# A change to a kernel

A Trainium2 kernel in raw Bass. Each change is traced through the code before it is run; then its result is given, and at the end why.

## The inputs

From the reference program:

~~~python
kernel_name = 'mk_sandwich_d2_jaxref_r8_d1d54d'
~~~

The reference program's inputs, by name, type and shape:

~~~text
L0_attn_x: float32 [2, 512, 512]
L0_attn_w_qkv: float32 [1536, 512]
L0_attn_w_o: float32 [512, 1024]
L0_attn_qc1_w: float32 [1024, 64, 3]
L0_attn_qc1_b: float32 [1024]
L0_attn_qc2_w: float32 [1024, 1024, 3]
L0_attn_qc2_b: float32 [1024]
L0_attn_kc1_w: float32 [256, 64, 3]
L0_attn_kc1_b: float32 [256]
L0_attn_kc2_w: float32 [256, 256, 3]
L0_attn_kc2_b: float32 [256]
L0_attn_key_temp: float32 [1]
L0_ffn_gate_w: int32 [1376, 512]
L0_ffn_gate_s: float32 [1376, 1]
L0_ffn_up_w: int32 [1376, 512]
L0_ffn_up_s: float32 [1376, 1]
L0_ffn_down_w: int32 [512, 1376]
L0_ffn_down_s: float32 [512, 1]
L1_attn_in_proj_w: float32 [18560, 512]
L1_attn_conv_w: float32 [10240, 1, 4]
L1_attn_conv_b: float32 [10240]
L1_attn_dt_bias: float32 [128]
L1_attn_A_log: float32 [128]
L1_attn_D: float32 [128]
L1_attn_norm_w: float32 [8192]
L1_attn_out_proj_w: float32 [512, 8192]
L1_ffn_up: float32 [16, 32, 128]
L1_ffn_down: float32 [16, 128, 32]
L1_ffn_perm: int32 [512]
~~~

## The kernel

This version passes the check below. Parts that the changes do not touch are left out, as marked.

~~~python
from contextlib import ExitStack
import concourse.bass as bass
from concourse import mybir
ALU = mybir.AluOpType
ACT = mybir.ActivationFunctionType
AX = mybir.AxisListType
F32 = mybir.dt.float32
F32R = mybir.dt.float32r
BF16 = mybir.dt.bfloat16
I32 = mybir.dt.int32
P = 128
B, S, D = 2, 512, 512
NT = B * S // P
ZB = S // P
KD = D // P
BANK = 512
LN_EPS = 1e-5
H0, KV0, HD = 16, 4, 64
LAT, KVD = H0 * HD, KV0 * HD
QT, KVT = LAT // P, KVD // P
TAPS = 3
PADT = TAPS - 1
HF = BANK // HD
# ... lines 24 to 41 left out
        self.ps = ctx.enter_context(nc.psum_tensor("ps", [P, 8, BANK], F32))
        self.x = keep("x", [P, NT, D])
        self.ident = keep("ident", [P, P])
        self.half = keep("half", [P, P])
# ... lines 46 to 50 left out
    def sem(self, name):
        self.sems.append(self.nc.alloc_semaphore(name))
        return self.sems[-1]
# ... lines 54 to 67 left out
    for n, (a_hi, a_lo, b_hi, b_lo) in enumerate(terms):
        pe.matmul(out, a_hi, b_hi, start=(n == 0), stop=False)
        pe.matmul(out, a_hi, b_lo, start=False, stop=False)
        last = pe.matmul(out, a_lo, b_hi, start=False, stop=(n == len(terms) - 1))
    return last
def norm_vector(dve, core, s, normed, x_loaded=None, low=None):
# ... lines 74 to 100 left out
def norm_tensor(pe, core, s, normed, low_done=None):
# ... lines 102 to 109 left out
def norm_scalar(act, core, s, xt_of):
    for t in range(NT):
        act.wait_ge(s.turned, t + 1)
        act.activation(xt_of(t), core.ps[:, t % 2, :].rearrange("p (k n) -> p k n", k=KD), ACT.Copy).then_inc(s.xt, 1)
# ... lines 114 to 121 left out
def add_vector(dve, core, s, t, src, scaled):
    dve.bn_stats(core.stats[:, t, :], src).then_inc(s.stats, 1)
# ... lines 124 to 126 left out
    dve.tensor_scalar(core.vare[:, t:t + 1], core.mv[:, t, 1:2], LN_EPS, None, ALU.add).then_inc(s.vare, 1)
# ... lines 128 to 130 left out
    dve.tensor_scalar(scaled[:, t % 2, :], src, core.mv[:, t, 0:1], core.rstd[:, t:t + 1],
                      ALU.subtract, ALU.mult).then_inc(s.scaled, 1)
def add_pool(pool, core, s, t, scaled, at=None):
    at = t if at is None else at
    pool.wait_ge(s.vare, t + 1)
    pool.tensor_tensor(core.rstd[:, t:t + 1], core.vare[:, t:t + 1], core.half[:, 0:1], ALU.pow).then_inc(s.rstd, 1)
    pool.wait_ge(s.scaled, t + 1)
    pool.tensor_tensor(core.x[:, at, :], core.x[:, at, :], scaled[:, t % 2, :], ALU.add).then_inc(s.added, 1)
# ... lines 139 to 146 stand in the diff
        q_tok = keep("q_tok", [P, NT, H0, HD])
        k_tok = keep("k_tok", [P, NT, KV0, HD])
        v_tok = keep("v_tok", [P, NT, KVD])
        neg = keep("neg", [P, P])
# ... lines 151 to 160 stand in the diff
            q_flat = q_tok[:, :, :, :].rearrange("p t h d -> p (t h d)")
            xt = q_flat[:, 0:XTN].rearrange("p (k b n) -> p k b n", k=KD, b=B)
            w1 = q_flat[:, XTN:XTN + NA * TAPS * P].rearrange("p (m t o) -> p m t o", m=NA, t=TAPS)
# ... lines 164 to 166 left out
            wqkv = eb("wqkv", [P, KD, LAT + 2 * KVD])
            b1 = eb("b1", [P, NA])
            pre = eb("pre", [P, 2, B, PADT + S])
            normed = k_tok[:, 0:4, :, :].rearrange("p (i t) h d -> p i (t h d)", i=2)
# ... lines 171 to 177 stand in the diff
            wo_loaded = core.sem("a_wo_loaded")
            ln = NormSems(core, "a")
            pads_zero = core.sem("a_pads_zero")
# ... lines 181 to 185 left out
            c1_done = core.sem("a_c1_done")
            v_ready = core.sem("a_v_ready")
            v_done = core.sem("a_v_done")
            with nc.Block() as blk:
                @blk.sync
                def _(sp):
                    sp.dma_start(core.ident[:, :], c_ident).then_inc(ident_loaded, 16)
                    for i in range(NT // 2):
                        sp.dma_start(x[:, 2 * i:2 * i + 2, :],
                                     x_in[2 * i * P:(2 * i + 2) * P, :].rearrange("(t p) d -> p t d", p=P)).then_inc(x_loaded[i], 16)
                    sp.dma_start(wqkv[:, :, :], w_qkv.rearrange("(k p) o -> p k o", p=P)).then_inc(wqkv_loaded, 16)
                    sp.dma_start(b1[:, :], b_c1).then_inc(b1_loaded, 16)
# ... lines 198 to 204 stand in the diff
                @blk.gpsimd
                def _(pool):
# ... lines 207 to 213 stand in the diff
                @blk.vector
                def _(dve):
                    norm_vector(dve, core, ln, normed, x_loaded)
                    for m in range(NA):
                        which, first = (0, m == 0) if m < QT else (1, m == QT)
                        dve.wait_ge(pre_done, 2 * (m + 1))
                        acc = head_sum[:, which, :, :]
                        src = pre[:, m % 2, :, PADT:]
                        if first:
                            dve.tensor_copy(acc, src).then_inc(summed, 1)
                        else:
                            dve.wait_ge(summed, m)
                            dve.tensor_tensor(acc, acc, src, ALU.add).then_inc(summed, 1)
                    for t in range(NT):
                        dve.wait_ge(v_ready, t + 1)
                        dve.tensor_copy(v_tok[:, t, :], ps[:, 6 + t % 2, 0:KVD]).then_inc(v_done, 1)
                @blk.scalar
                def _(act):
# ... lines 232 to 242 stand in the diff
                            if m >= 2 and b == 0:
                                act.wait_ge(c1_ready, 2 * (m - 1))
                                act.wait_ge(summed, m - 1)
                            act.activation(pre[:, m % 2, b, PADT:], ps[:, (2 * m + b) % 4, :], ACT.Copy).then_inc(pre_done, 1)
# ... lines 247 to 250 left out
                def _(pe):
# ... lines 252 to 255 left out
                    pe.wait_ge(pads_zero, 4)
                    def conv1(m):
                        for b in range(B):
                            pe.wait_ge(pre_done, 2 * m + b + 1)
                            if m >= 1:
                                pe.wait_ge(c1_done, 2 * (m - 1) + b + 1)
# ... lines 262 to 277 left out
                    for t in range(NT):
                        b, z = divmod(t, ZB)
                        if t >= 2:
                            pe.wait_ge(v_done, t - 1)
                        for back in range(2):
                            for k in range(KD):
                                last = pe.matmul(ps[:, 6 + t % 2, back * P:(back + 1) * P],
                                                 xt[:, k, b, 1 - back + z * P:1 - back + (z + 1) * P],
                                                 wqkv[:, k, LAT + KVD + back * P:LAT + KVD + (back + 1) * P],
                                                 start=(k == 0), stop=(k == KD - 1))
# ... lines 288 to 310 stand in the diff
            ssc_done = core.sem("a_ssc_done")
            rn_done = core.sem("a_rn_done")
            rnt_done = core.sem("a_rnt_done")
# ... lines 314 to 425 stand in the diff
            GQ = H0 // KV0
            wo = sb("wo", [P, QT, D])
            k_twice = sb("k_twice", [P, NT, KV0, 2, HD])
            qt = sb("qt", [P, QT, B * S])
            kt = sb("kt", [P, KV0, B * S])
# ... lines 431 to 446 left out
            pt_ready = core.sem("a_pt_ready")
            pt_done = core.sem("a_pt_done")
# ... lines 449 to 454 stand in the diff
            NU = len(units)
            tiles_before = [0]
            for b, z, kv in units:
                tiles_before.append(tiles_before[-1] + z + 1)
            order = [b * ZB + z for b, z, kv in units if kv == 0]
            PV_BANK, OUT_BANK = 6, 7
            NW = QT // KV0
            LAG = 3
            with nc.Block() as blk:
# ... lines 464 to 469 stand in the diff
                        for j in range(TURNS):
                            n = t * TURNS + j
                            if n == TURNS - 1:
# ... lines 473 to 475 left out
                            for i in range(4):
                                if j < TURNS - 1:
                                    src = q_tok[:, t, 8 * j + 2 * i:8 * j + 2 * i + 2, :].rearrange("p h d -> p (h d)")
                                else:
                                    src = k_twice[:, t, i, :, :].rearrange("p e d -> p (e d)")
                                last = pe.transpose(ps[:, n % 4, i * P:(i + 1) * P], src, core.ident[:, :])
                            last.then_inc(turn_ready, 1)
                    pe.wait_ge(turn_done, NT * TURNS)
                    def scores(u):
                        b, z, kv = units[u]
                        wide = (z + 1) * P
                        for i in range(GQ):
                            h = kv * GQ + i
                            at = slice((h % 2) * HD, (h % 2 + 1) * HD)
                            if u >= 1:
                                pe.wait_ge(exp_done, (u - 1) * GQ + i + 1)
                            pe.matmul(ps[:, i, 0:wide], qt[at, h // 2, b * S + z * P:b * S + (z + 1) * P],
                                      kt[at, kv, b * S:b * S + wide], start=True, stop=True).then_inc(sc_ready, 1)
                    def turn(u):
# ... lines 495 to 515 left out
                    def project(n):
                        j, part = divmod(n, KV0)
                        t = order[j]
                        if part == 0:
                            pe.wait_ge(ot_done, 2 * KV0 * (j + 1))
# ... lines 521 to 529 left out
                    for u in range(NU + KV0 + LAG):
# ... lines 531 to 534 left out
                        if u >= KV0 + LAG:
                            project(u - KV0 - LAG)
                        if 1 <= u < NU + 1:
                            turn(u - 1)
                @blk.scalar
                def _(act):
# ... lines 541 to 547 stand in the diff
                        if u < NU:
                            b, z, kv = units[u]
                            wide = (z + 1) * P
                            for i in range(GQ):
# ... lines 552 to 556 left out
                                act.activation(prob[:, u % 2, i, 0:wide], ps[:, i, 0:wide], ACT.Exp,
                                               bias=nmax[:, u % 2, i:i + 1],
                                               accum_out=psum_row[:, u % 2, i:i + 1]).then_inc(exp_done, 1)
                        if u >= 1:
                            for k in range(units[u - 1][1] + 1):
# ... lines 562 to 565 left out
                                act.activation(prob_t[:, (u - 1) % 2, k, :, :],
                                               ps[:, 4 + n % 2, :].rearrange("p (i n) -> p i n", i=GQ), ACT.Copy).then_inc(pt_done, 1)
                @blk.vector
                def _(dve):
                    def top(u, i):
                        b, z, kv = units[u]
                        n = u * GQ + i
                        own = ps[:, i, z * P:(z + 1) * P]
# ... lines 574 to 594 left out
                    def add(j):
# ... lines 596 to 598 left out
                    for e in range(2):
                        dve.tensor_copy(k_twice[:, :, :, e, :], k_tok[:, :, :, :]).then_inc(twice_done, 1)
# ... lines 601 to 613 left out
                def _(pool):
                    for u in range(NU + KV0 + LAG):
                        if u < NU:
                            b, z, kv = units[u]
                            for i in range(GQ):
                                pool.wait_ge(rsum_done, u * GQ + i + 1)
                                p = prob[:, u % 2, i, 0:(z + 1) * P]
                                pool.tensor_tensor(p, p, rsum[:, u % 2, i:i + 1].to_broadcast([P, (z + 1) * P]),
# ... lines 622 to 627 stand in the diff
    with ExitStack() as inner:
        def sb(name, shape, dt=F32):
            return inner.enter_context(nc.sbuf_tensor(name, shape, dt))
        RING = 3
# ... lines 632 to 637 left out
        w_lo = sb("f_w_lo", [P, RING, 2, KD, P], F32R)
        wd_lo = sb("f_wd_lo", [P, FT, D], F32R)
        w_hi = sb("f_w_hi", [P, RING, 2, KD, P], F32R)
# ... lines 641 to 651 left out
        wd_loaded, scales_loaded, w_high, w_low, wd_high, wd_low = (core.sem("f_" + n) for n in (
# ... lines 653 to 658 left out
        with nc.Block() as blk:
            @blk.sync
            def _(sp):
# ... lines 662 to 674 left out
            def _(dve):
# ... lines 676 to 711 left out
            def _(pool):
                norm_pool(pool, core, ln)
                for t in range(NT):
                    add_pool(pool, core, ad, t, scaled)
            @blk.scalar
            def _(act):
# ... lines 718 to 742 left out
            def _(pe):
                norm_tensor(pe, core, ln, normed, xt_lo_done)
                pe.wait_ge(xt_lo_done, NT)
                for n in range(FT * B):
# ... lines 747 to 752 left out
                    cols = slice(b * S, (b + 1) * S)
# ... lines 754 to 766 left out
def state_space(core, w_conv_in, w_gate_in, w_dt, w_out1, chan_wb, dt_bias, a_log, norm_w, c_keep):
    nc, ps, x = core.nc, core.ps, core.x
# ... lines 769 to 773 left out
    with ExitStack() as outer:
# ... lines 775 to 781 left out
        with ExitStack() as inner:
            def sb(name, shape, dt=F32):
                return inner.enter_context(nc.sbuf_tensor(name, shape, dt))
# ... lines 785 to 825 left out
            with nc.Block() as blk:
# ... lines 827 to 844 left out
                def _(pool):
                    pool.memset(ones[:, :], 1.0).then_inc(ones_set, 1)
                    norm_pool(pool, core, ln)
# ... lines 848 to 895 left out
                def _(dve):
# ... lines 897 to 912 left out
                    TERMS = 6
# ... lines 914 to 955 left out
        with ExitStack() as inner:
            def sb(name, shape, dt=F32):
                return inner.enter_context(nc.sbuf_tensor(name, shape, dt))
            RING, MIXES, GATES, YS = 4, 6, 5, 3
# ... lines 960 to 1157 left out
                def turn(bb, i):
                    wait(pe, "feat_done", g, bb, i + 3)
                    if i == 0:
                        wait(pe, "cb_done", g, bb, 1)
                    else:
                        wait(pe, "state_done", g, bb, 2 * i)
                    for z in range(ZB):
                        last = pe.transpose(ps[:, SPARE_C, cols(z)], feat[:, i % RING, cols(z)], core.ident[:, :])
                    last.then_inc(s["hst_ready"], 1)
# ... lines 1167 to 1443 left out
                def square(bb, i):
                    wait(pool, "y_done", g, bb, i + 1)
                    if i == 0:
                        wait(pool, "sum_ready", g, bb, 0)
                    to = sq_sum[:, :] if i == 0 else sq[:, i % 2, :]
                    pool.tensor_tensor(to, y[:, y_at(g, bb, i), :], y[:, y_at(g, bb, i), :], ALU.mult).then_inc(s["sq_done"], 1)
                    if i >= 1:
                        wait(pool, "sq_done", g, bb, i + 1)
                        wait(pool, "sq_added", g, bb, i - 1)
                        pool.tensor_tensor(sq_sum[:, :], sq_sum[:, :], sq[:, i % 2, :], ALU.add).then_inc(s["sq_added"], 1)
# ... lines 1454 to 1487 left out
                def _(sp):
                    sp.dma_start(keep_ls[:, :], c_keep).then_inc(s["const_loaded"], 16)
                    groups(sp, loads)
                @blk.tensor
                def _(pe):
                    pe.wait_ge(s["ones_set"], 1)
                    groups(pe, on_tensor)
                @blk.scalar
                def _(act):
                    groups(act, on_scalar)
                @blk.vector
                def _(dve):
                    dve.wait_ge(s["const_loaded"], 16)
                    groups(dve, on_vector)
                @blk.gpsimd
                def _(pool):
                    pool.memset(ones[:, :], 1.0).then_inc(s["ones_set"], 1)
                    pool.memset(acc[:, :, :], 0.0).then_inc(s["acc_zero"], 1)
                    groups(pool, on_pool)
# ... lines 1507 to 1513 left out
                def _(sp):
                    sp.dma_start(x_old[:, :, :], x_saved).then_inc(x_back, 16)
# ... lines 1516 to 1533 left out
                def _(pool):
                    pool.wait_ge(ad.vare, 1)
                    pool.tensor_tensor(core.rstd[:, :], core.vare[:, :], core.half[:, 0:NT], ALU.pow).then_inc(ad.rstd, 1)
                    pool.wait_ge(x_back, 16)
                    for t in range(1, NT, 2):
                        pool.wait_ge(ad.scaled, t + 1)
                        pool.tensor_tensor(x[:, t, :], x_old[:, t, :], scaled[:, t, :], ALU.add).then_inc(ad.added, 1)
def head_mlp(core, w_up2, w_down2, perm, c_iota, out):
    nc, ps, x = core.nc, core.ps, core.x
# ... lines 1543 to 1545 left out
        def sb(name, shape, dt=F32):
            return inner.enter_context(nc.sbuf_tensor(name, shape, dt))
# ... lines 1548 to 1633 left out
                def measure(t):
                    dve.wait_ge(y_ready, t + 1)
                    dve.bn_stats(core.stats[:, t, :], ps[:, y_bank(t), :]).then_inc(ad.stats, 1)
                    dve.wait_ge(ad.stats, t + 1)
                    dve.bn_aggr(core.mv[:, t, :], core.stats[:, t, :]).then_inc(ad.aggr, 1)
                    dve.wait_ge(ad.aggr, t + 1)
                    dve.tensor_scalar(core.vare[:, t:t + 1], core.mv[:, t, 1:2], LN_EPS, None, ALU.add).then_inc(ad.vare, 1)
                def scale(t):
                    dve.wait_ge(ad.rstd, t + 1)
                    if t >= 2 and t - 2 not in LATE_OWN:
                        dve.wait_ge(ad.added, t - 2 - own_before(t - 2) + 1)
                    if t >= 2 and t - 2 in LATE_OWN:
                        dve.wait_ge(sum_own, own_before(t - 2) + 1)
                    dve.tensor_scalar(scaled[:, t % 2, :], ps[:, y_bank(t), :], core.mv[:, t, 0:1], core.rstd[:, t:t + 1],
                                      ALU.subtract, ALU.mult).then_inc(ad.scaled, 1)
                    if t in LATE_OWN:
                        dve.wait_ge(ad.scaled, t + 1)
                        dve.tensor_tensor(x[:, t, :], x[:, t, :], scaled[:, t % 2, :], ALU.add).then_inc(sum_own, 1)
# ... lines 1652 to 1678 left out
            def _(pool):
                norm_pool(pool, core, ln)
                for t in range(NT + 1):
                    if t < NT:
                        pool.wait_ge(ad.vare, t + 1)
                        pool.tensor_tensor(core.rstd[:, t:t + 1], core.vare[:, t:t + 1], core.half[:, 0:1],
                                           ALU.pow).then_inc(ad.rstd, 1)
                    if t >= 1 and t - 1 not in LATE_OWN:
                        pool.wait_ge(ad.scaled, t)
                        pool.tensor_tensor(x[:, t - 1, :], x[:, t - 1, :], scaled[:, (t - 1) % 2, :], ALU.add).then_inc(ad.added, 1)
# ... lines 1689 to 1715 left out
                def turn(t):
                    pe.wait_ge(ln.normed, t + 1)
                    if t >= 2:
                        pe.wait_ge(xt_lo_done, t - 1 if t <= HALF else t)
                    for k in range(KD):
                        last = pe.transpose(ps[:, turn_bank(t), k * P:(k + 1) * P], normed[:, t % 2, k * P:(k + 1) * P],
                                            core.ident[:, :])
                    last.then_inc(ln.turned, 1)
# ... lines 1724 to 1796 left out
    for name, src, tiles in (("w_c1q", "L0_attn_qc1_w", QT), ("w_c1k", "L0_attn_kc1_w", KVT)):
# ... lines 1798 to 1854 left out
        core = Core(nc, ctx)
# ... lines 1856 to 1877 left out
~~~

## The check

Each version is built for the chip and then run in the instruction-level simulator with its race detector on. The run must end, and the outputs must be finite and agree with the reference within bounds. A version can fail by a data race, a semaphore race, a deadlock, NaN or inf, wrong values, a read of memory that it has not written, or a refusal by the build. The simulator fills memory that was never written with NaN and refuses most reads of bytes that still belong to an earlier tile.

## Change 1, to the kernel above

~~~diff
--- before.py
+++ after.py
@@ -139,8 +139,9 @@
 def attention(core, x_in, w_qkv, w_o, w_c1q, w_c1k, b_c1, w_c2q, w_c2k, b_c2q, b_c2k, key_temp,
               c_ident, c_neg, c_sel, c_cos, c_sin):
     nc, ps, x = core.nc, core.ps, core.x
-    QCHUNKS = QT
     NA = QT + KVT
+    RAWS, WS, PAIRS, JT = 2, 3, S // 2, NT // 2
+    NI = 4 * QT
     with ExitStack() as outer:
         def keep(name, shape, dt=F32):
             return outer.enter_context(nc.sbuf_tensor(name, shape, dt))
@@ -151,10 +152,10 @@
         with ExitStack() as inner:
             def sb(name, shape, dt=F32):
                 return inner.enter_context(nc.sbuf_tensor(name, shape, dt))
-            q1 = sb("q1", [P, QT, B, PADT + S])
+            q1 = sb("q1", [P, QT, B, 2, 1 + S // 2])
             k1 = sb("k1", [P, KVT, B, PADT + S])
             head_sum = sb("head_sum", [P, 2, B, S])
-            w2 = sb("w2", [P, QCHUNKS, TAPS, BANK])
+            w2 = sb("w2", [P, RAWS, TAPS, BANK])
             w2k = sb("w2k", [P, KVT, TAPS, KVD])
             sel = sb("sel", [P, BANK + KVD])
             XTN = KD * B * (1 + S)
@@ -171,7 +172,7 @@
             x_loaded = [core.sem(f"a_x_loaded{i}") for i in range(NT // 2)]
             wqkv_loaded = core.sem("a_wqkv_loaded")
             w1_loaded = core.sem("a_w1_loaded")
-            w2_loaded = [core.sem(f"a_w2_loaded{c}") for c in range(QCHUNKS)]
+            w2_loaded = [core.sem(f"a_w2_loaded{i}") for i in range(RAWS)]
             small_loaded = core.sem("a_small_loaded")
             ident_loaded = core.sem("a_ident_loaded")
             b1_loaded = core.sem("a_b1_loaded")
@@ -198,7 +199,7 @@
                     sp.dma_start(w1[:, 0:QT, :, :], w_c1q.rearrange("m p t o -> p m t o")).then_inc(w1_loaded, 16)
                     sp.dma_start(w1[:, QT:NA, :, :], w_c1k.rearrange("m p t o -> p m t o")).then_inc(w1_loaded, 16)
                     sp.dma_start(sel[:, :], c_sel).then_inc(small_loaded, 16)
-                    for c in range(QCHUNKS):
+                    for c in range(RAWS):
                         sp.dma_start(w2[:, c, :, :], w_c2q[0, :, c * TAPS:(c + 1) * TAPS, :]).then_inc(w2_loaded[c], 16)
                     sp.dma_start(w2k[:, :, :, :], w_c2k.rearrange("k p t o -> p k t o")).then_inc(small_loaded, 16)
                     sp.dma_start(neg[:, :], c_neg).then_inc(small_loaded, 16)
@@ -207,7 +208,7 @@
                     pool.memset(core.half[:, :], -0.5).then_inc(half_set, 1)
                     pool.memset(xt[:, :, :, 0:1], 0.0).then_inc(pads_zero, 1)
                     pool.memset(pre[:, :, :, 0:PADT], 0.0).then_inc(pads_zero, 1)
-                    pool.memset(q1[:, :, :, 0:PADT], 0.0).then_inc(pads_zero, 1)
+                    pool.memset(q1[:, :, :, :, 0:1], 0.0).then_inc(pads_zero, 1)
                     pool.memset(k1[:, :, :, 0:PADT], 0.0).then_inc(pads_zero, 1)
                     pool.wait_ge(half_set, 1)
                     norm_pool(pool, core, ln)
@@ -232,11 +233,14 @@
                     norm_scalar(act, core, ln, lambda t: xt[:, :, t // ZB, 1 + (t % ZB) * P:1 + (t % ZB + 1) * P])
                     act.wait_ge(b1_loaded, 16)
                     def store_conv1(m):
-                        dst = q1[:, m] if m < QT else k1[:, m - QT]
                         for b in range(B):
                             act.wait_ge(c1_ready, 2 * m + b + 1)
-                            act.activation(dst[:, b, PADT:], ps[:, 4 + b, :], ACT.Identity,
-                                           bias=b1[:, m:m + 1]).then_inc(c1_done, 1)
+                            if m < QT:
+                                act.activation(q1[:, m, b, :, 1:], ps[:, 4 + b, :].rearrange("p (j e) -> p e j", e=2),
+                                               ACT.Identity, bias=b1[:, m:m + 1]).then_inc(c1_done, 1)
+                            else:
+                                act.activation(k1[:, m - QT, b, PADT:], ps[:, 4 + b, :], ACT.Identity,
+                                               bias=b1[:, m:m + 1]).then_inc(c1_done, 1)
                     for m in range(NA):
                         for b in range(B):
                             act.wait_ge(pre_ready, 2 * m + b + 1)
@@ -288,23 +292,33 @@
                         last.then_inc(v_ready, 1)
                     conv1(NA - 1)
             early.close()
-            cos = sb("cos", [P, ZB, HD // 2])
-            sin = sb("sin", [P, ZB, HD // 2])
+            cos = sb("cos", [P, 2, ZB, HD // 2])
+            sin = sb("sin", [P, 2, ZB, HD // 2])
             bq = sb("bq", [P, LAT])
             bk = sb("bk", [P, KVD])
             temp = sb("temp", [P, 1])
-            raw = sb("raw", [P, 2, HF, HD])
-            sq = sb("sq", [P, 2, HF, HD])
+            t_hi = sb("t_hi", [P, WS, 2, B, PAIRS], F32R)
+            t_lo = sb("t_lo", [P, WS, 2, B, PAIRS], F32R)
+            w_hi = sb("w_hi", [P, WS, 2, BANK], F32R)
+            w_lo = sb("w_lo", [P, WS, 2, BANK], F32R)
+            raw = sb("raw", [P, 2, KV0, HD])
+            sq = sb("sq", [P, HF, HD])
             unit = sb("unit", [P, 2, HF, HD])
-            rot = sb("rot", [P, 2, 4, HF, HD // 2])
-            ss = sb("ss", [P, 2, HF])
-            ssc = sb("ssc", [P, 2, HF])
-            rn = sb("rn", [P, 2, HF])
-            rnt = sb("rnt", [P, 2, HF])
+            rot = sb("rot", [P, 4, HF, HD // 2])
+            ss = sb("ss", [P, HF])
+            ssc = sb("ssc", [P, HF])
+            rn = sb("rn", [P, HF])
+            rnt = sb("rnt", [P, HF])
+            x_flat = x[:, :, :].rearrange("p t d -> p (t d)")
+            ends = x_flat[:, 0:2 * BANK].rearrange("p (i n) -> p i n", i=2)
+            mixed = x_flat[:, 2 * BANK:6 * BANK].rearrange("p (i k n) -> p i k n", i=2, k=2)
+            t_raw = x_flat[:, 6 * BANK:8 * BANK].rearrange("p (k b n) -> p k b n", k=2, b=B)
             rope_loaded = core.sem("a_rope_loaded")
-            w2b_loaded = [core.sem(f"a_w2b_loaded{c}") for c in range(QCHUNKS)]
+            bias_twice = core.sem("a_bias_twice")
+            ends_done, mixed_done, w_high, w_low, t_one, t_two, t_high, t_low, item_done, pass_ready, early_done, part_done, final_done = (
+                core.sem("a_" + name) for name in ("ends_done", "mixed_done", "w_high", "w_low", "t_one", "t_two", "t_high", "t_low",
+                                                   "item_done", "pass_ready", "early_done", "part_done", "final_done"))
             c2_ready = core.sem("a_c2_ready")
-            chunk_read = core.sem("a_chunk_read")
             raw_done = core.sem("a_raw_done")
             sq_done = core.sem("a_sq_done")
             ss_done = core.sem("a_ss_done")
@@ -314,112 +328,277 @@
             unit_done = core.sem("a_unit_done")
             rot_done = core.sem("a_rot_done")
             rope_done = core.sem("a_rope_done")
-            units = [("k", 0, t) for t in range(NT)] + [("q", n, t) for n in range(2) for t in range(NT)]
+            NK = NT
+            units = [("k", 0, t, 0) for t in range(NT)] + [("q", n, j, e) for n in range(2) for j in range(JT) for e in range(2)]
+            INNER = 2 * QT
+            def inner_item(r):
+                return r < INNER
+            def tile_of(j, e):
+                return j // 2 * ZB + j % 2 * 2 + e
+            def part(n, j, e):
+                return q_tok[:, tile_of(j, e), n * HF:(n + 1) * HF, :].rearrange("p h d -> p (h d)")
+            def pass_of(r):
+                return r // QT, r // QT % 2, r % QT
+            def wait_pass(eng, p, j):
+                if p < 2 and j == JT - 1:
+                    eng.wait_ge(item_done, (p + 1) * QT)
+                else:
+                    eng.wait_ge(pass_ready, (JT - 1) * min(p, 2) + JT * max(p - 2, 0) + j + 1)
+            START = 2
+            ROPE_AT = {0: 3 * QT + 2, 1: 4 * QT + 2}
+            def schedule(prepare, rope_k, evict, rope_q):
+                for r in range(START):
+                    prepare(r)
+                rope_k()
+                for r in range(START, 5 * QT + 3):
+                    if r < NI:
+                        prepare(r)
+                    if r % QT == 1 and r > QT:
+                        evict(r // QT - 1)
+                    for n, at in ROPE_AT.items():
+                        if at <= r <= at + QT:
+                            rope_q(n * 2 * JT + r - at, r - at < QT)
             with nc.Block() as blk:
                 @blk.sync
                 def _(sp):
-                    sp.dma_start(cos[:, :, :], c_cos.rearrange("(z p) j -> p z j", p=P)).then_inc(rope_loaded, 16)
-                    sp.dma_start(sin[:, :, :], c_sin.rearrange("(z p) j -> p z j", p=P)).then_inc(rope_loaded, 16)
+                    with nc.allow_non_contiguous_dma(reason="rope tables, once"):
+                        for table, src in ((cos, c_cos), (sin, c_sin)):
+                            sp.dma_start(table[:, 0, :, :], src.rearrange("(z p) j -> p z j", p=P)).then_inc(rope_loaded, 16)
+                            sp.dma_start(table[:, 1, :, :].rearrange("p (z e) j -> p z (e j)", e=2),
+                                         src.rearrange("(z p e) j -> p z (e j)", p=P, e=2)).then_inc(rope_loaded, 16)
                     sp.dma_start(bk[:, :], b_c2k.partition_broadcast(P)).then_inc(rope_loaded, 16)
                     sp.dma_start(bq[:, :], b_c2q.partition_broadcast(P)).then_inc(rope_loaded, 16)
                     sp.dma_start(temp[:, :], key_temp.partition_broadcast(P)).then_inc(rope_loaded, 16)
-                    for c in range(QCHUNKS):
-                        sp.wait_ge(chunk_read, c + 1)
-                        sp.dma_start(w2[:, c, :, :], w_c2q[1, :, c * TAPS:(c + 1) * TAPS, :]).then_inc(w2b_loaded[c], 16)
+                    for r in range(RAWS, NI):
+                        p, n, c = pass_of(r)
+                        if inner_item(r - RAWS):
+                            sp.wait_ge(mixed_done, 2 * (r - RAWS + 1))
+                        else:
+                            sp.wait_ge(w_low, r - RAWS + 1)
+                        taps = w_c2q[n, :, c * TAPS:(c + 1) * TAPS, :]
+                        if inner_item(r):
+                            sp.dma_start(w2[:, r % RAWS, :, :], taps).then_inc(w2_loaded[r % RAWS], 16)
+                        else:
+                            sp.dma_start(w2[:, r % RAWS, 0:TAPS:2, :], taps[:, 0:TAPS:2, :]).then_inc(w2_loaded[r % RAWS], 16)
                 @blk.tensor
                 def _(pe):
                     pe.wait_ge(small_loaded, 48)
-                    for u, (kind, n, t) in enumerate(units):
-                        b, z = divmod(t, ZB)
+                    for u in range(NK):
+                        b, z = divmod(u, ZB)
                         if u >= 4:
                             pe.wait_ge(raw_done, u - 3)
-                        bank = u % 4
-                        src, tiles, wide = (k1, KVT, KVD) if kind == "k" else (q1, QT, BANK)
-                        dst = ps[:, bank, 0:wide]
-                        for c in range(tiles):
-                            if kind == "q" and t == 0:
-                                pe.wait_ge((w2_loaded, w2b_loaded)[n][c], 16)
+                        dst = ps[:, u % 4, 0:KVD]
+                        for c in range(KVT):
                             for tap in range(TAPS):
-                                w = w2k[:, c, tap, :] if kind == "k" else w2[:, c, tap, :]
-                                mm = pe.matmul(dst, src[:, c, b, z * P + tap:(z + 1) * P + tap], w,
-                                               start=(c == 0 and tap == 0), stop=False)
-                            if kind == "q" and n == 0 and t == NT - 1:
-                                mm.then_inc(chunk_read, 1)
-                        other = head_sum[:, 1 if kind == "q" else 0, b, z * P:(z + 1) * P]
-                        pe.matmul(dst, other, sel[:, BANK:] if kind == "k" else sel[:, 0:BANK],
+                                pe.matmul(dst, k1[:, c, b, z * P + tap:(z + 1) * P + tap], w2k[:, c, tap, :],
+                                          start=(c == 0 and tap == 0), stop=False)
+                        pe.matmul(dst, head_sum[:, 0, b, z * P:(z + 1) * P], sel[:, BANK:],
                                   start=False, stop=True).then_inc(c2_ready, 1)
+                    for r in range(NI):
+                        p, n, c = pass_of(r)
+                        closing = not inner_item(r)
+                        pe.wait_ge(w_low, r + 1)
+                        pe.wait_ge(t_low, r + 1)
+                        for j in range(JT):
+                            b, half = divmod(j, 2)
+                            cols = slice(half * P, (half + 1) * P)
+                            if c == 0 and p == 0 and j == 0:
+                                pe.wait_ge(raw_done, NK)
+                            if c == 0 and 1 <= p <= 2:
+                                pe.wait_ge(part_done, 2 * (JT * (p - 1) + j + 1))
+                            if c == 0 and p == 3:
+                                pe.wait_ge(final_done, 2 * (j + 1))
+                            for kind in range(2):
+                                dst = ps[:, 2 * j + kind, :]
+                                a_hi, a_lo = t_hi[:, r % WS, kind, b, cols], t_lo[:, r % WS, kind, b, cols]
+                                pe.matmul(dst, a_hi, w_hi[:, r % WS, kind, :], start=(c == 0), stop=False)
+                                pe.matmul(dst, a_hi, w_lo[:, r % WS, kind, :], start=False, stop=False)
+                                last = pe.matmul(dst, a_lo, w_hi[:, r % WS, kind, :], start=False,
+                                                 stop=(c == QT - 1 and not closing))
+                            if j == JT - 1:
+                                last.then_inc(item_done, 1)
+                            elif c == QT - 1 and not closing:
+                                last.then_inc(pass_ready, 1)
+                            if c == QT - 1 and closing:
+                                for e in range(2):
+                                    tokens = head_sum[:, 1, b, half * 2 * P + e:(half + 1) * 2 * P:2]
+                                    last = pe.matmul(ps[:, 2 * j + e, :], tokens, sel[:, 0:BANK], start=False, stop=True)
+                                last.then_inc(pass_ready, 1)
                 @blk.vector
                 def _(dve):
-                    dve.wait_ge(rope_loaded, 80)
+                    def prepare(r):
+                        p, n, c = pass_of(r)
+                        even, odd = q1[:, c, :, 0, :], q1[:, c, :, 1, :]
+                        if r >= 1:
+                            dve.wait_ge(t_low, r)
+                        if inner_item(r):
+                            dve.tensor_tensor(t_raw[:, 0, :, :], odd[:, :, 0:PAIRS], even[:, :, 1:], ALU.add).then_inc(t_one, 1)
+                            dve.wait_ge(ends_done, r + 1)
+                            if r >= 2:
+                                dve.wait_ge(w_low, r - 1)
+                            for kind, op in ((0, ALU.add), (1, ALU.subtract)):
+                                dve.tensor_tensor(mixed[:, r % 2, kind, :], ends[:, r % 2, :], w2[:, r % RAWS, 1, :],
+                                                  op).then_inc(mixed_done, 1)
+                            src = mixed[:, r % 2, :, :]
+                        else:
+                            dve.tensor_tensor(t_raw[:, 0, :, :], even[:, :, 0:PAIRS], even[:, :, 1:], ALU.subtract).then_inc(t_one, 1)
+                            src = w2[:, r % RAWS, 0:TAPS:2, :]
+                        dve.wait_ge(w_high, r + 1)
+                        dve.tensor_tensor(w_lo[:, r % WS, :, :], src, w_hi[:, r % WS, :, :].bitcast(F32),
+                                          ALU.subtract).then_inc(w_low, 1)
+                    def evict(p):
+                        n = p % 2
+                        for j in range(JT):
+                            wait_pass(dve, p, j)
+                            if p < 2:
+                                both = unit[:, j % 2, :, :].rearrange("p h d -> p (h d)")
+                                dve.tensor_tensor(both, ps[:, 2 * j, :], bq[:, n * BANK:(n + 1) * BANK], ALU.add).then_inc(early_done, 1)
+                                dve.wait_ge(early_done, JT * p + j + 1)
+                                dve.tensor_tensor(part(n, j, 0), both, ps[:, 2 * j + 1, :], ALU.add).then_inc(part_done, 1)
+                                dve.tensor_tensor(part(n, j, 1), both, ps[:, 2 * j + 1, :], ALU.subtract).then_inc(part_done, 1)
+                            else:
+                                for e in range(2):
+                                    dve.scalar_tensor_tensor(out=part(n, j, e), in0=part(n, j, e), scalar=0.5, in1=ps[:, 2 * j + e, :],
+                                                             op0=ALU.mult, op1=ALU.add).then_inc(final_done, 1)
                     def first(u):
-                        kind, n, t = units[u]
-                        heads = KV0 if kind == "k" else HF
-                        bias = bk[:, :] if kind == "k" else bq[:, n * BANK:(n + 1) * BANK]
-                        r = raw[:, u % 2, 0:heads, :]
                         dve.wait_ge(c2_ready, u + 1)
                         if u >= 2:
                             dve.wait_ge(sq_done, u - 1)
-                        dve.tensor_tensor(r.rearrange("p h d -> p (h d)"), ps[:, u % 4, 0:heads * HD], bias,
+                        dve.tensor_tensor(raw[:, u % 2, :, :].rearrange("p h d -> p (h d)"), ps[:, u % 4, 0:KVD], bk[:, :],
                                           ALU.add).then_inc(raw_done, 1)
-                    def second(u):
-                        kind, n, t = units[u]
+                    def measure(u):
+                        kind, n, t, e = units[u]
                         heads = KV0 if kind == "k" else HF
                         dve.wait_ge(sq_done, u + 1)
-                        dve.tensor_reduce(ss[:, u % 2, 0:heads], sq[:, u % 2, 0:heads, :], AX.X, ALU.add).then_inc(ss_done, 1)
+                        if u >= 1:
+                            dve.wait_ge(ssc_done, u)
+                        dve.tensor_reduce(ss[:, 0:heads], sq[:, 0:heads, :], AX.X, ALU.add).then_inc(ss_done, 1)
                         dve.wait_ge(ss_done, u + 1)
-                        dve.tensor_scalar(ssc[:, u % 2, 0:heads], ss[:, u % 2, 0:heads], 1e-24,
-                                          1.0 if kind == "k" else float(HD), ALU.max, ALU.mult).then_inc(ssc_done, 1)
+                        if u >= 1:
+                            dve.wait_ge(rn_done, u)
+                        dve.tensor_scalar(ssc[:, 0:heads], ss[:, 0:heads], 1e-24, 1.0 if kind == "k" else float(HD),
+                                          ALU.max, ALU.mult).then_inc(ssc_done, 1)
+                    def scale(u):
+                        kind, n, t, e = units[u]
+                        heads = KV0 if kind == "k" else HF
                         dve.wait_ge(rn_done, u + 1)
-                        dve.tensor_scalar(rnt[:, u % 2, 0:heads], rn[:, u % 2, 0:heads],
-                                          temp[:, 0:1] if kind == "k" else 1.0, None, ALU.mult).then_inc(rnt_done, 1)
-                        dve.wait_ge(rnt_done, u + 1)
+                        if kind == "k":
+                            dve.tensor_scalar(rnt[:, 0:heads], rn[:, 0:heads], temp[:, 0:1], None, ALU.mult).then_inc(rnt_done, 1)
+                            dve.wait_ge(rnt_done, u + 1)
+                            src, by = raw[:, u % 2, :, :], rnt
+                        else:
+                            src, by = q_tok[:, tile_of(t, e), n * HF:(n + 1) * HF, :], rn
                         if u >= 2:
                             dve.wait_ge(rot_done, 4 * (u - 1))
-                        dve.tensor_tensor(unit[:, u % 2, 0:heads, :], raw[:, u % 2, 0:heads, :],
-                                          rnt[:, u % 2, 0:heads].unsqueeze(2).to_broadcast([P, heads, HD]),
+                        dve.tensor_tensor(unit[:, u % 2, 0:heads, :], src, by[:, 0:heads].unsqueeze(2).to_broadcast([P, heads, HD]),
                                           ALU.mult).then_inc(unit_done, 1)
-                    def third(u):
-                        kind, n, t = units[u]
+                    def turn(u):
+                        kind, n, t, e = units[u]
                         heads = KV0 if kind == "k" else HF
-                        r = rot[:, u % 2, :, 0:heads, :]
+                        dst = k_tok[:, t, :, :] if kind == "k" else q_tok[:, tile_of(t, e), n * HF:(n + 1) * HF, :]
                         dve.wait_ge(rot_done, 4 * (u + 1))
-                        for part, op in ((0, ALU.subtract), (1, ALU.add)):
-                            at = slice(part * HD // 2, (part + 1) * HD // 2)
-                            if kind == "k":
-                                dve.tensor_tensor(k_tok[:, t, :, at], r[:, 2 * part], r[:, 2 * part + 1],
-                                                  op).then_inc(rope_done, 1)
-                            else:
-                                dve.tensor_tensor(q_tok[:, t, n * HF:(n + 1) * HF, at], r[:, 2 * part],
-                                                  r[:, 2 * part + 1], op).then_inc(rope_done, 1)
-                    for u in range(len(units) + 1):
-                        if u < len(units):
-                            first(u)
+                        dve.wait_ge(unit_done, u + 1)
+                        for half, op in ((0, ALU.subtract), (1, ALU.add)):
+                            dve.tensor_tensor(dst[:, :, half * HD // 2:(half + 1) * HD // 2], rot[:, 2 * half, 0:heads, :],
+                                              rot[:, 2 * half + 1, 0:heads, :], op).then_inc(rope_done, 1)
+                    def rope_k():
+                        dve.wait_ge(rope_loaded, 16 * 7)
+                        for u in range(NK + 1):
+                            if u < NK:
+                                first(u)
+                                measure(u)
+                            if u >= 1:
+                                turn(u - 1)
+                            if u < NK:
+                                scale(u)
+                        dve.wait_ge(bias_twice, 1)
+                    def rope_q(v, own):
+                        u = NK + v
+                        if own:
+                            measure(u)
+                        if v % (2 * JT) >= 1 or not own:
+                            turn(u - 1)
+                        if own:
+                            scale(u)
+                    schedule(prepare, rope_k, evict, rope_q)
+                @blk.scalar
+                def _(act):
+                    def prepare(r):
+                        p, n, c = pass_of(r)
+                        if r >= WS:
+                            act.wait_ge(item_done, r - WS + 1)
+                        act.wait_ge(t_one, r + 1)
+                        act.wait_ge(t_two, r + 1)
+                        act.activation(t_hi[:, r % WS, :, :, :], t_raw[:, :, :, :], ACT.Copy).then_inc(t_high, 1)
+                        if inner_item(r):
+                            act.wait_ge(mixed_done, 2 * (r + 1))
+                            act.activation(w_hi[:, r % WS, :, :], mixed[:, r % 2, :, :], ACT.Copy).then_inc(w_high, 1)
+                        else:
+                            act.wait_ge(w2_loaded[r % RAWS], 16 * (r // RAWS + 1))
+                            act.activation(w_hi[:, r % WS, :, :], w2[:, r % RAWS, 0:TAPS:2, :], ACT.Copy).then_inc(w_high, 1)
+                    def square(u):
+                        kind, n, t, e = units[u]
+                        if kind == "k":
+                            heads, src = KV0, raw[:, u % 2, :, :]
+                            act.wait_ge(raw_done, u + 1)
+                        else:
+                            heads, src = HF, q_tok[:, tile_of(t, e), n * HF:(n + 1) * HF, :]
+                            act.wait_ge(final_done, u - NK + 1)
                         if u >= 1:
-                            third(u - 1)
-                        if u < len(units):
-                            second(u)
+                            act.wait_ge(ss_done, u)
+                        act.activation(sq[:, 0:heads, :], src, ACT.Square).then_inc(sq_done, 1)
+                    def rope_k():
+                        for u in range(NK):
+                            square(u)
+                        act.wait_ge(rope_loaded, 16 * 7)
+                        act.activation(bq[:, :], bq[:, :], ACT.Copy, scale=2.0).then_inc(bias_twice, 1)
+                    def rope_q(v, own):
+                        if own:
+                            square(NK + v)
+                    schedule(prepare, rope_k, lambda p: None, rope_q)
                 @blk.gpsimd
                 def _(pool):
-                    pool.wait_ge(rope_loaded, 80)
-                    for u, (kind, n, t) in enumerate(units):
+                    def prepare(r):
+                        p, n, c = pass_of(r)
+                        even, odd = q1[:, c, :, 0, :], q1[:, c, :, 1, :]
+                        if inner_item(r):
+                            pool.wait_ge(w2_loaded[r % RAWS], 16 * (r // RAWS + 1))
+                            if r >= 2:
+                                pool.wait_ge(mixed_done, 2 * (r - 1))
+                            pool.tensor_tensor(ends[:, r % 2, :], w2[:, r % RAWS, 0, :], w2[:, r % RAWS, 2, :], ALU.add).then_inc(ends_done, 1)
+                        if r >= 1:
+                            pool.wait_ge(t_low, r)
+                        if inner_item(r):
+                            pool.tensor_tensor(t_raw[:, 1, :, :], even[:, :, 1:], odd[:, :, 0:PAIRS], ALU.subtract).then_inc(t_two, 1)
+                        else:
+                            pool.tensor_tensor(t_raw[:, 1, :, :], odd[:, :, 1:], odd[:, :, 0:PAIRS], ALU.subtract).then_inc(t_two, 1)
+                        pool.wait_ge(t_high, r + 1)
+                        pool.tensor_tensor(t_lo[:, r % WS, :, :, :], t_raw[:, :, :, :], t_hi[:, r % WS, :, :, :].bitcast(F32),
+                                           ALU.subtract).then_inc(t_low, 1)
+                    def rope(u):
+                        kind, n, t, e = units[u]
                         heads = KV0 if kind == "k" else HF
-                        r = raw[:, u % 2, 0:heads, :]
-                        pool.wait_ge(raw_done, u + 1)
-                        if u >= 2:
-                            pool.wait_ge(ss_done, u - 1)
-                        pool.tensor_tensor(sq[:, u % 2, 0:heads, :], r, r, ALU.mult).then_inc(sq_done, 1)
                         pool.wait_ge(ssc_done, u + 1)
-                        pool.tensor_tensor(rn[:, u % 2, 0:heads], ssc[:, u % 2, 0:heads], core.half[:, 0:heads],
-                                           ALU.pow).then_inc(rn_done, 1)
+                        if u >= 1:
+                            pool.wait_ge(unit_done, u)
+                        pool.tensor_tensor(rn[:, 0:heads], ssc[:, 0:heads], core.half[:, 0:heads], ALU.pow).then_inc(rn_done, 1)
                         pool.wait_ge(unit_done, u + 1)
-                        if u >= 2:
-                            pool.wait_ge(rope_done, 2 * (u - 1))
+                        if u >= 1:
+                            pool.wait_ge(rope_done, 2 * u)
                         pair = unit[:, u % 2, 0:heads, :].rearrange("p h (j e) -> p h j e", e=2)
-                        z = t % ZB
-                        for i, (e, table) in enumerate(((0, cos), (1, sin), (0, sin), (1, cos))):
-                            pool.tensor_tensor(rot[:, u % 2, i, 0:heads, :], pair[:, :, :, e],
-                                               table[:, z:z + 1, :].to_broadcast([P, heads, HD // 2]),
+                        which, z = (0, t % ZB) if kind == "k" else (1, t % 2 * 2 + e)
+                        for i, (side, table) in enumerate(((0, cos), (1, sin), (0, sin), (1, cos))):
+                            pool.tensor_tensor(rot[:, i, 0:heads, :], pair[:, :, :, side],
+                                               table[:, which, z:z + 1, :].to_broadcast([P, heads, HD // 2]),
                                                ALU.mult).then_inc(rot_done, 1)
+                    def rope_k():
+                        pool.wait_ge(rope_loaded, 16 * 7)
+                        for u in range(NK):
+                            rope(u)
+                    def rope_q(v, own):
+                        if own:
+                            rope(NK + v)
+                    schedule(prepare, rope_k, lambda p: None, rope_q)
         with ExitStack() as inner:
             def sb(name, shape, dt=F32):
                 return inner.enter_context(nc.sbuf_tensor(name, shape, dt))
@@ -449,6 +628,7 @@
             pv_ready = core.sem("a_pv_ready")
             ot_done = core.sem("a_ot_done")
             wo_ready = core.sem("a_wo_ready")
+            x_back = core.sem("a_x_back")
             ad = AddSems(core, "a_add")
             TURNS = (QT + KV0) // 4
             units = [(b, z, kv) for b in range(B) for z in reversed(range(ZB)) for kv in range(KV0)]
@@ -464,6 +644,7 @@
                 @blk.sync
                 def _(sp):
                     sp.dma_start(wo[:, :, :], w_o.rearrange("(k p) o -> p k o", p=P)).then_inc(wo_loaded, 16)
+                    sp.dma_start(x[:, :, :], x_in.rearrange("(t p) d -> p t d", p=P)).then_inc(x_back, 16)
                 @blk.tensor
                 def _(pe):
                     for t in range(NT):
@@ -541,7 +722,8 @@
                     for t in range(NT):
                         for j in range(TURNS):
                             n = t * TURNS + j
-                            dst = qt[:, 4 * j:4 * j + 4, t * P:(t + 1) * P] if j < TURNS - 1 else kt[:, :, t * P:(t + 1) * P]
+                            at = t // 2 * 2 * P + t % 2
+                            dst = qt[:, 4 * j:4 * j + 4, at:at + 2 * P - 1:2] if j < TURNS - 1 else kt[:, :, t * P:(t + 1) * P]
                             act.wait_ge(turn_ready, n + 1)
                             act.activation(dst, ps[:, n % 4, :].rearrange("p (i n) -> p i n", i=4), ACT.Copy).then_inc(turn_done, 1)
                     for u in range(NU + 1):
@@ -622,6 +804,8 @@
                                                    ALU.mult).then_inc(prob_done, 1)
                         if u >= KV0 + LAG and (u - KV0 - LAG) % KV0 == KV0 - 1:
                             j = (u - KV0 - LAG) // KV0
+                            if j == 0:
+                                pool.wait_ge(x_back, 16)
                             add_pool(pool, core, ad, j, scaled, order[j])
 def feed_forward(core, w_gate, w_up, w_down, s_gate, s_up, s_down):
     nc, ps, x = core.nc, core.ps, core.x
~~~

### Trace

1. Hunks in order.
- Constants: `RAWS, WS, PAIRS, JT = 2, 3, 256, 4`, `NI = 32`; `QCHUNKS` goes.
- `q1` becomes [P,8,2,2,257], split by token parity; `w2` shrinks from 8 slots to 2.
- `w2_loaded` becomes 2 semaphores; the first block loads 2 chunks; the q1 pad memset moves.
- `store_conv1` writes q1 by parity.
- The second block is rewritten: `t_hi/t_lo/w_hi/w_lo` rings of 3, `ends/mixed/t_raw` laid over `x`, PSUM banks 0-7, and 14 new semaphores.
- Third block: `x` is reloaded under `x_back`, `qt` is written with step 2, and Pool waits on `x_back`.

2. Is the algebra right? even[j+1]=x[2j], odd[j+1]=x[2j+1], and index 0 is the pad. The inner passes form A=(x[2j-1]+x[2j])(w0+w2+w1) and C=(x[2j]-x[2j-1])(w0+w2-w1). (A+C)/2 = x[2j](w0+w2)+x[2j-1]w1. The outer pass adds (x[2j-2]-x[2j])w0, which gives the causal output for token 2j. (A-C)/2 plus (x[2j+1]-x[2j-1])w2 gives token 2j+1. The bias enters as 2b by `scale=2.0` and is halved by `scalar=0.5`. The sums agree with the three-tap convolution.

3. Token order. `tile_of(j,e)` = (j//2)·4+(j%2)·2+e holds tokens half·256+2p+e. For t=7, `at`=769 and the slice ends at 1024 with 128 columns, so `qt` returns to natural order before the mask. Rope table 1 stores (z e) at index z·2+e, and Pool reads `t % 2 * 2 + e`. The `tokens` slice also steps 2 from half·256+e. All three orders match.

4. Space, in bytes. x 16384, ident and half 1024, q_tok 32768, k_tok and v_tok 16384, neg 512: 67072. q1 32896, k1 8224, head_sum 8192, w2 12288, w2k 6144, sel 3072: 137888. Tables 2048, biases and temp 5124, four rings 49152, raw and sq 4096, unit and rot 8192, small 128: 206628. About 208 KiB leaves about 6,200 for the small core tensors in left-out lines (stats, mv, vare, rstd are a few hundred bytes). The overlays end at 8·512=4096 elements, exactly x. Semaphores: 15 new plus 2 `w2_loaded` replace 17 old ones, so the count is unchanged.

5. Can a w2 slot be overwritten early? For r=2, SP waits `mixed_done` 2, which follows both DVE reads of tap 1, and these follow `ends_done` 1, Pool's read of taps 0 and 2. For r=17 it waits 32; for r=18 it waits `w_low` 17, after DVE and, through `w_high`, ACT. Each semaphore gets its next 16 only after the previous count was consumed, so `16 * (r // RAWS + 1)` has one meaning.

6. Ring and scratch reuse.
- ACT waits `item_done` r-2 before slot r%3, so item r-3 is finished. Pool's t_lo follows through `t_high`, DVE's w_lo through `w_high`.
- t_raw: DVE and Pool both wait `t_low` r, and the Pool read behind it followed ACT's read.
- mixed: `w_low` r-1 covers item r-2. ends: `mixed_done` 2(r-1) covers item r-2.
No unordered pair remains here.

7. PSUM. The k phase uses banks 0-3 and item 0 waits `raw_done` 8. Pass 1, j=0 waits `part_done` 2; pass 2, j=3 waits 16; pass 3 waits `final_done` 2(j+1). In the other direction pass 0 supplies `pass_ready` 1, 2, 3 and, for j=3, `item_done` 8; pass 1 supplies 4-6 and `item_done` 16; pass 2 starts at 7, where `wait_pass` computes 3·2+0+0+1=7; pass 3 starts at 11. DVE thus reads banks 2j and 2j+1 only after PE finished that pair. Each bank has one group per pass, opened at c=0, so no `start` clears another group's bits. Each VectorE instruction takes one PSUM input, as the Trainium skill's PSUM page demands.

8. Does the schedule lock? r=0,1: DVE issues t_one, Pool ends and t_two, ACT t_high, then `mixed_done` gives w_high; Pool's t_lo follows. `rope_k` then needs PE's k phase and `rope_loaded` 112. r=9: ACT needs item 6 done, then evict(0) needs item 7, all prepared. Item 8 waits for that evict, and prepare(11) needs item 8, so no circle. r=25: evict(2) needs item 23. r=33: evict(3) needs item 31, whose prepare ran at r=31. The range ends at 42, exactly the last `turn`.

9. Rope handshakes. DVE runs measure(u), turn(u-1), scale(u); Pool waits `ssc_done` u+1, then `unit_done` u+1 and `rope_done` 2u. At u=8, 16 rope increments exist. At r=34, the n=0 tail runs turn(15), raising `rope_done` to 32, then unit 16 begins. ACT's `final_done` v+1 follows the same n, j, e order as evict. Single buffers: sq waits `ss_done` u, ss waits `ssc_done` u, ssc waits `rn_done` u, rn waits `unit_done` u, rot waits `rope_done` 2u. They close.

10. evict borrows `unit` in passes 0 and 1. The last Pool reads of it ended before turn(7), by `rot_done` 32. At j=2 slot 0 is rewritten after the j=0 reads on the same engine; between them DVE waited `early_done` for j=1, issued later on the strict-FIFO VectorE. Writing `both` and reading it is fenced by `early_done`. The later read of `part` in evict(2) passes through PE's `part_done` waits.

11. Is `x` safe? The first block's norm readers end at the block boundary. The reload uses the same "(t p) d" tiling, and Pool waits `x_back` 16 before its first add, j=0; later adds follow it. bq doubling follows `rope_loaded` 112 (seven DMAs), and DVE waits `bias_twice`.

12. Operands. The q1 pad memset has free dims 8,2,2,1 and the ACT store reads PSUM at step 2, which is slow but element-aligned. The f32r hi/lo split with three products is the form feed_forward already uses; its left-out lines do not show whether Pool writes F32R there. The Trainium skill does not say anything against it.

13. No fault was met. The riskiest access is the overlay on `x`, closed by `pool.wait_ge(x_back, 16)`, followed by the evict banks, closed by `wait_pass` and the `part_done` waits. Residual risk lies in space and in builder rules for F32R. The forecast is a pass.

Verdict before the run: it passes the check (chance of passing: 83 in 100).

### Result

The version deadlocked.

~~~text
DeadlockException: Deadlock detected!
simulate(): machine quiescent with 13 timeline(s) still parked — deadlock:
  Core 0: DVE is stuck at I-2200 (TensorScalarPtr, kernel.py:461): a_pass_ready (Sem139) is 14 and must be >= 15. Everything found on this core that adds to it has run; PE I-1612 (Matmult, kernel.py:425) is the last in program order.
  Core 0: PL is stuck at I-2874 (EventSemaphore, just before kernel.py:584): a_ssc_done (Sem147) is 23 and must be >= 24. DVE I-2216 (TensorScalarPtr, kernel.py:479) would add 1, but comes 11 instructions after I-2200, where DVE is stuck.
  Core 0: PE is stuck at I-2890 (EventSemaphore, just
~~~

## Trying a fix

DVE is stuck in `wait_pass` with `a_pass_ready` at 14 and 15 wanted; the message is cut at the PE entry. PE raises this semaphore 3+3+4+4 = 14 times over passes 0 to 3, and pass 3, j=3 needs exactly 14. A wait for 15 is p=4, j=0, a pass that does not exist. In `schedule`, `if r % QT == 1 and r > QT:` holds at r = 9, 17, 25, 33 and also 41, because the range runs to 42 for the last `rope_q` calls. So `evict(4)` precedes `measure(23)`, and Pool lacks `a_ssc_done` 24. The repair must stop evictions after r=33. Shortening the range would lose the rope tail, and extra increments would let DVE reprocess finished queries, so the condition is bounded. No other printed place repeats the slip.

~~~diff
--- before.py
+++ after.py
@@ -354,5 +354,5 @@
                     if r < NI:
                         prepare(r)
-                    if r % QT == 1 and r > QT:
+                    if r % QT == 1 and QT < r <= NI + 1:
                         evict(r // QT - 1)
                     for n, at in ROPE_AT.items():
~~~

With NI = 32 the bound keeps r = 9, 17, 25 and 33, one eviction per pass, and drops 41. DVE then issues `measure(23)`, `turn(22)` and `scale(23)` at r=41, which release Pool, and `turn(23)` at r=42. No semaphore count or space total changes. The scratch rings and PSUM handshakes close when recounted. The remaining risk is a fault in the third block or in the values that the deadlock hid, such as the strided `qt` order, which looks right. Chance of passing: 90 in 100.

The patched version passed the check.

The patched version passed, so the bounded condition cures the deadlock, and no later fault appeared in the check; it was not run on a chip. The patch adds no wait, gives up no overlap, and keeps the four evictions and the rope tail of the change. The forecast's worry about the strided `qt` order and the third block did not come true. No other printed place needs mending.

## Why change 1 failed

The rule is that a wait for a count can end only if the program's increments of that semaphore add up to at least that count. Before the change, the loop `for u in range(len(units) + 1)` also ran past its last item, but `if u < len(units):` guarded `first` and `second`, so its extra trip ran only `third`. A chip would hang too: the Trainium skill's page on debugging hangs lists unsatisfiable semaphore waits as a cause.

The trace in hindsight. Step 8 went wrong. It walked the evictions up to "r=33: evict(3) needs item 31" and then said "The range ends at 42, exactly the last `turn`". The range end was tested only against `rope_q`; the loop's other condition was assumed to stop at 33. Testing `r % QT == 1` on the trips after 33 gives 41, and `r // QT - 1` gives 4, beyond the four passes that `NI = 4 * QT` allows.

Step 7 computed the start of pass 3, 11, but never set PE's total against the largest value that the calls of `evict` can ask for.

Step 13's "No fault was met" falls with step 8, and it placed the residual risk in space and in builder rules for F32R, neither of which stopped the patched version. The byte total in step 4 recounts to 206628, and its semaphore count holds.

To carry over. When a software-pipelined loop runs past its last item to drain a later stage, list every trip on which each stage's condition fires, tail trips included. Compare the largest wait value reached with the total number of increments.
